# A change to a kernel

A Trainium2 kernel in raw Bass for eight cores. Each change is traced through the code before it is run; then its result is given, and at the end why.

## The inputs

From the reference program:

~~~python
kernel_name = 'mk_seq_postln_d1_jaxref_1024_6d8f92'
def setup_inputs(seed: int = 0):
    np.random.seed(seed)
    _w = jnp.asarray
    def _L0_attn_setup():
        import jax, jax.numpy as jnp
        import numpy as np
        import math
        B, S, DM, H = (4, 4096, 1024, 16)
        HD = DM // H
        key = jax.random.key(seed)
        ks = jax.random.split(key, 5)
        def xavier(k, shape):
            bound = math.sqrt(6.0 / (shape[0] + shape[1]))
            return jax.random.uniform(k, shape, jnp.float32, -bound, bound)
        return {'x': jax.random.normal(ks[0], (B, S, DM), jnp.float32), 'Wq': xavier(ks[1], (DM, DM)), 'Wk': xavier(ks[2], (DM, DM)), 'Wv': xavier(ks[3], (DM, DM)), 'Wfc': xavier(ks[4], (DM, DM))}
    _L0_attn_in = _L0_attn_setup()
    def _L0_ffn_setup():
        import jax, jax.numpy as jnp
        import numpy as np
        B, S, DIM = (4, 4096, 1024)
        BASE_COUPLING = 0.1
        NUM_CYCLES = 3
        def _gelu(x):
            return jax.nn.gelu(x, approximate=False)
        def _coupling_net(h, w1, b1, w2, b2, w3, b3, w4, b4):
            h = _gelu(h @ w1 + b1)
            h = _gelu(h @ w2 + b2)
            h = _gelu(h @ w3 + b3)
            return jax.nn.sigmoid(h @ w4 + b4)
        def _global_net(h, w1, b1, w2, b2, w3, b3):
            h = _gelu(h @ w1 + b1)
            h = _gelu(h @ w2 + b2)
            return jax.nn.sigmoid(h @ w3 + b3)
        def _twist(x):
            o_r, o_i, p_r, p_i = jnp.split(x, 4, axis=-1)
            return jnp.concatenate([p_r, -p_i, -o_r, o_i], axis=-1)
        key = jax.random.key(seed)
        ks = jax.random.split(key, 9)
        d = DIM
        def w(k, fan_in, fan_out):
            return jax.random.normal(k, (fan_in, fan_out), dtype=jnp.float32) / np.sqrt(fan_in).astype(np.float32)
        inp = {'x': jax.random.normal(ks[0], (B, S, d), dtype=jnp.float32)}
        cn_dims = [(d, d), (d, d // 2), (d // 2, d // 4), (d // 4, 1)]
        for i, (a, b) in enumerate(cn_dims):
            inp[f'cn_w{i + 1}'] = w(ks[1 + i], a, b)
            inp[f'cn_b{i + 1}'] = jnp.zeros((b,), dtype=jnp.float32)
        gc_dims = [(d, d // 2), (d // 2, d // 4), (d // 4, 1)]
        for i, (a, b) in enumerate(gc_dims):
            inp[f'gc_w{i + 1}'] = w(ks[5 + i], a, b)
            inp[f'gc_b{i + 1}'] = jnp.zeros((b,), dtype=jnp.float32)
        inp['adaptive_range'] = jnp.full((1,), 0.2, dtype=jnp.float32)
        return inp
    _L0_ffn_in = _L0_ffn_setup()
    _d = {
        "L0_attn_x": _L0_attn_in["x"],
        "L0_attn_Wq": _L0_attn_in["Wq"],
        "L0_attn_Wk": _L0_attn_in["Wk"],
        "L0_attn_Wv": _L0_attn_in["Wv"],
        "L0_attn_Wfc": _L0_attn_in["Wfc"],
        "L0_ffn_cn_w1": _L0_ffn_in["cn_w1"],
        "L0_ffn_cn_b1": _L0_ffn_in["cn_b1"],
        "L0_ffn_cn_w2": _L0_ffn_in["cn_w2"],
        "L0_ffn_cn_b2": _L0_ffn_in["cn_b2"],
        "L0_ffn_cn_w3": _L0_ffn_in["cn_w3"],
        "L0_ffn_cn_b3": _L0_ffn_in["cn_b3"],
        "L0_ffn_cn_w4": _L0_ffn_in["cn_w4"],
        "L0_ffn_cn_b4": _L0_ffn_in["cn_b4"],
        "L0_ffn_gc_w1": _L0_ffn_in["gc_w1"],
        "L0_ffn_gc_b1": _L0_ffn_in["gc_b1"],
        "L0_ffn_gc_w2": _L0_ffn_in["gc_w2"],
        "L0_ffn_gc_b2": _L0_ffn_in["gc_b2"],
        "L0_ffn_gc_w3": _L0_ffn_in["gc_w3"],
        "L0_ffn_gc_b3": _L0_ffn_in["gc_b3"],
        "L0_ffn_adaptive_range": _L0_ffn_in["adaptive_range"],
    }
    _x0 = _d["L0_attn_x"]
    _d["L0_attn_x"] = jax.random.normal(jax.random.fold_in(jax.random.key(seed), 1), (16, 2048, 1024), dtype=_x0.dtype)
    del _x0
    return _d
~~~

## The kernel

This version passes the check below. Parts that the changes do not touch are left out, as marked.

~~~python
import numpy as np
from contextlib import ExitStack
import concourse.bass as bass
import concourse.mybir as mybir
from concourse.bass_utils import run_bass_kernel_spmd
F32 = mybir.dt.float32
BF16 = mybir.dt.bfloat16
AF = mybir.ActivationFunctionType
ALU = mybir.AluOpType
AX = mybir.AxisListType
NCORES = 8
NTOK = 4096
D = 1024
NB = 8
NU = 128
NT = 32
LN_EPS = 1e-5
# ... lines 18 to 27 left out
IDX = {}
def add_dense(kind, a, c, slot=None):
    IDX[(kind, a, c)] = len(DENSE)
# ... lines 31 to 33 left out
def plan():
    f = 0
    for t in range(NSLOT):
        p, r = t % 16, t // 16
        if t >= LAG_FC and (t - LAG_FC) % 4 == 0 and (t - LAG_FC) // 4 < NT:
# ... lines 39 to 41 left out
        elif r < NB and p in QKV_ORD:
            for ch in (2 * QKV_ORD[p], 2 * QKV_ORD[p] + 1):
                add_dense("VQK"[ch // 8], r, ch % 8, t)
        elif r == NB and p in QKV_ORD:
# ... lines 46 to 48 left out
    for n in range(1, NB):
# ... lines 50 to 52 left out
N_ATT_DENSE = IDX[("Y", 1, 0)]
EVN, ADDN, BANK, PREV = [], [], [], []
_last = {}
for _i, (_k, _a, _c) in enumerate(DENSE):
    EVN.append((EVN[-1] if EVN else 0) + (0 if _k == "FC" else 1))
# ... lines 58 to 62 left out
def build_nc():
    nc = bass.Bass("TRN2", target_bir_lowering=False)
    es = ExitStack()
    def din(name, shape):
        return nc.dram_tensor(name, shape, F32, kind="ExternalInput")
    dxT = din("xT", [NB, 128, 4096])
# ... lines 69 to 73 left out
    dw4 = din("w4", [128, 256])
# ... lines 75 to 81 left out
    dout = nc.dram_tensor("out", [NTOK, D], F32, kind="ExternalOutput")
    sD_ = nc.dram_tensor("s_scr", [NT, 128, D], F32, kind="Internal")
    x1D = nc.dram_tensor("x1_scr", [NT, 128, D], BF16, kind="Internal")
    gD = nc.dram_tensor("g_scr", [NB, 1536], F32, kind="Internal")
    vD = nc.dram_tensor("v_scr", [2, 512, D], BF16, kind="Internal")
    BASE = (nc.sbuf_base + 63) // 64 * 64
    def at(name, cols, dtype, o):
        t = nc.alloc_sbuf_tensor_at(name, [128, cols], dtype, offset=BASE + o)
        assert BASE + o + cols * mybir.dt.size(dtype) <= nc.sbuf_top, name
        return t
# ... lines 92 to 118 left out
    w4 = at("w4", 256, BF16, 18432)
# ... lines 120 to 122 left out
    gcol = [at("gcol%d" % i, 12, F32, 29696 + 64 * i) for i in range(2)]
    coef = [at("coef%d" % i, 20, F32, 29824 + 128 * i) for i in range(2)]
    ctmp = at("ctmp", 128, F32, 30080)
    yY = [at("Y0", 4096, F32, 147712), at("Y1", 4096, F32, 98304)]
    zZ = [at("Z0", 4096, F32, 81920), at("Z1", 4096, F32, 114688)]
    h1 = [at("h1%d" % i, 4096, BF16, 131072 + 8192 * i) for i in range(2)]
    h2 = at("h2", 2048, BF16, 164096)
    h3 = at("h3", 1024, BF16, 168192)
    th = at("th", 512, F32, 170240)
    tmp = [at("tmp%d" % i, 512, F32, 172288 + 2048 * i) for i in range(4)]
    tmv = [at("tmv%d" % i, 512, F32, o) for i, o in enumerate((207104, 30720))]
    A1 = [at("A1%d" % i, 512, F32, o) for i, o in enumerate(
        (18944, 20992, 23040, 25088, 27136, 61440, 63488, 205056))]
# ... lines 136 to 141 stand in the diff
        co[0] += (cols * mybir.dt.size(dtype) + 31) // 32 * 32
        return t
    pk = col("pk_sb", 24, F32)
    st = col("st", NT * 12, F32)
    ag = col("ag", NT * 2, F32)
    rs = col("rs", NT, F32)
    vt = col("vt", 4, F32)
    red = col("red", NT * 8, F32)
    mhalf = col("mhalf", 4, F32)
    cc = col("cc", 8, F32)
# ... lines 152 to 158 left out
    S = [bank("S0"), bank("S1")]
    TB = bank("T")
    AVB = bank("AV")
    XB = bank("X")
    DB = [bank("D0"), bank("D1"), bank("D2")]
    L2B = [S[0], S[1], TB, AVB]
    L3B = [XB, DB[2]]
    TBh = TB[:, :].bitcast(BF16)
    XBh = XB[:, :].bitcast(BF16)
    def sem(name):
# ... lines 169 to 176 stand in the diff
    sNM, sRC, sNORM, sAVo, sADD, sBN, sAG, sXB, sRED, sG, sM, sV, sA, sFN, sCO, sWN, sGC, sMB, sB = (
# ... lines 178 to 183 stand in the diff
    dMK, dID, dPK, dW1, dW2, dG, dGs = (sem(n) for n in ("dMK", "dID", "dPK", "dW1", "dW2", "dG", "dGs"))
    B1C, B2C, B3C, GB1, GB2 = 0, 8, 12, 15, 19
    def tensor_program(te):
        def scores(u):
            b, uu = divmod(u, 16)
            if u == 0:
                te.wait_ge(dMK, 32)
            if uu % 8 == 0:
                te.wait_ge(dQK[uu // 8], (96, 64)[uu // 8] * (b + 1))
            if u >= 2:
                te.wait_ge(sEXP, u - 1)
            for g in range(4):
                o = uu * 512 + g
                mm = te.matmul(S[u % 2][:, g * 128:(g + 1) * 128],
                               bass.AP(QX, o, [[8192, 72], [4, 128]]),
                               bass.AP(KX, o, [[8192, 72], [4, 128]]),
                               start=True, stop=True)
            mm.then_inc(sS, 1)
        def transposes(u):
# ... lines 203 to 207 left out
            for g in range(4):
                mm = te.transpose(TBh[:, g * 128:(g + 1) * 128],
                                  Pn[u % 3][:, g * 128:(g + 1) * 128], ident[:, :])
            mm.then_inc(sT, 1)
        def weighted_sum(u):
# ... lines 213 to 221 left out
            for g in range(4):
                mm = te.matmul(AVB[:, g * 128:(g + 1) * 128],
# ... lines 224 to 226 left out
            mm.then_inc(sAV, 1)
        def x1_transposes(j):
# ... lines 229 to 231 left out
            for k in range(8):
                mm = te.transpose(XBh[:, k * 128:(k + 1) * 128],
                                  x1b[j % 2][:, k * 128:(k + 1) * 128], ident[:, :])
            mm.then_inc(sX, 1)
        def dense(i):
            kind, a, c = DENSE[i]
            if PREV[i] is not None:
                te.wait_ge(sEV, EVN[PREV[i]])
                if ADDN[PREV[i]]:
                    te.wait_ge(sADD, ADDN[PREV[i]])
            if c == 0:
# ... lines 243 to 255 left out
                if kind == "Z" and a == 0:
                    te.wait_ge(sWN, 1)
            out = DB[BANK[i]][:, :]
            for k in range(8):
# ... lines 260 to 265 left out
                else:
                    if kind == "Z" and k < 4:
                        l = w1n[:, k * 1024 + c * 128: k * 1024 + c * 128 + 128]
                    else:
                        w = {"Q": wq, "K": wk, "Y": w1, "Z": w1}[kind]
                        kk = k - 4 if kind == "Z" else k
                        l = w[:, kk * 1024 + c * 128: kk * 1024 + c * 128 + 128]
                    r = xT[a % 2][:, k * 512:(k + 1) * 512]
                mm = te.matmul(out, l, r, start=(k == 0), stop=(k == 7))
            mm.then_inc(sDN, 1)
        def layer2(q, ks):
# ... lines 277 to 288 left out
            for k in ks:
                if c == 0:
                    te.wait_ge(sHA, 8 * n + k + 1)
                else:
                    te.wait_ge(sHB, 16 * n + 8 * (c - 1) + k + 1)
                for m in range(4):
                    mm = te.matmul(L2B[m][:, :], w2[:, k * 512 + m * 128: k * 512 + m * 128 + 128],
                                   h1[q % 2][:, k * 512:(k + 1) * 512],
                                   start=(k == 0), stop=(k == 7))
            if ks[-1] == 7:
                mm.then_inc(sL2, 1)
        def layer3(q):
            if q == 0:
                te.wait_ge(sXe, NT)
                te.wait_ge(sEV, EVN[N_ATT_DENSE - 1])
                te.wait_ge(sADD, 2 * NT)
            else:
                te.wait_ge(sTH, q)
            for k in range(4):
                te.wait_ge(sH2, 4 * q + k + 1)
                for m in range(2):
                    mm = te.matmul(L3B[m][:, :], w3[:, k * 256 + m * 128: k * 256 + m * 128 + 128],
                                   h2[:, k * 512:(k + 1) * 512], start=(k == 0), stop=(k == 3))
            mm.then_inc(sL3, 1)
        def layer4(q):
            te.wait_ge(sH3, 2 * q + 2)
            for k in range(2):
# ... lines 316 to 321 stand in the diff
            for m in range(4):
                for k in range(8):
                    mm = te.matmul(S[0][:, m * 2: m * 2 + 2], gw1[:, k * 512 + m * 128: k * 512 + m * 128 + 128],
                                   gc[:, k * 2: k * 2 + 2], start=(k == 0), stop=(k == 7))
            mm.then_inc(sGP, 1)
        def global2():
            te.wait_ge(sGA, 1)
            for m in range(2):
                for k in range(4):
                    mm = te.matmul(S[1][:, m * 2: m * 2 + 2], gw2[:, k * 256 + m * 128: k * 256 + m * 128 + 128],
                                   gh1[:, k * 2: k * 2 + 2], start=(k == 0), stop=(k == 3))
            mm.then_inc(sGP, 1)
        def global3():
            te.wait_ge(sGA, 2)
            for k in range(2):
                mm = te.matmul(TB[:, 0:2], gw3[:, k * 128:(k + 1) * 128], gh2[:, k * 2: k * 2 + 2],
                               start=(k == 0), stop=(k == 1))
            mm.then_inc(sGP, 1)
        for t in range(NSLOT):
# ... lines 341 to 355 left out
            if t >= LAG_X and (t - LAG_X) % 4 == 0 and (t - LAG_X) // 4 < NT:
                x1_transposes((t - LAG_X) // 4)
        for n in range(NB):
            q = 3 * n
            f = [IDX[("YZ"[i // 8], n + 1, i % 8)] for i in range(16)] if n + 1 < NB else []
            if n > 0:
                for i in f[0:1]:
                    dense(i)
                layer3(q)
# ... lines 365 to 370 stand in the diff
            else:
                dense(f[1])
                layer3(q)
                dense(f[2])
                global1()
                dense(f[3])
                global2()
                layer4(q)
                global3()
                dense(f[4])
                dense(f[5])
                f = f[6:]
            layer2(q + 1, range(0, 4))
            for i in f[0:1]:
                dense(i)
            layer2(q + 1, range(4, 8))
            for i in f[1:2]:
                dense(i)
            layer3(q + 1)
# ... lines 390 to 395 stand in the diff
            for i in f[6:7]:
                dense(i)
            layer2(q + 2, range(3, 6))
            for i in f[7:8]:
                dense(i)
            layer2(q + 2, range(6, 8))
            for i in f[8:9]:
                dense(i)
# ... lines 404 to 410 stand in the diff
        def exps(u):
            a.wait_ge(sNM, u + 1)
            if u >= 2:
                a.wait_ge(sNORM, u - 1)
            for g in range(4):
                j = (u % 3) * 4 + g
                ins = a.activation(Pe[u % 2][:, g * 128:(g + 1) * 128], S[u % 2][:, g * 128:(g + 1) * 128],
                                   AF.Exp, bias=nm[:, j:j + 1], scale=1.0, accum_out=ls[:, j:j + 1])
            ins.then_inc(sEXP, 1)
        def evict(i):
            kind, b, c = DENSE[i]
            src = DB[BANK[i]][:, :]
            a.wait_ge(sDN, i + 1)
            if kind == "V":
# ... lines 425 to 427 left out
                a.activation(Vs[v % 2][:, (c % 2) * 512: (c % 2) * 512 + 512], src, AF.Copy).then_inc(sEV, 1)
            elif kind == "Q":
                if c == 0 and b >= 1:
                    a.wait_ge(dQK[1], 64 * b)
                a.activation(bass.AP(Qs, c * 32, [[4096, 128], [256, 16], [1, 32]]),
                             src.rearrange("p (u t) -> p u t", u=16), AF.Copy, scale=0.125).then_inc(sEV, 1)
            elif kind == "K":
                a.activation(bass.AP(Ks, c * 32, [[4096, 128], [256, 16], [1, 32]]),
                             src.rearrange("p (u t) -> p u t", u=16), AF.Copy).then_inc(sEV, 1)
            else:
                if b == 0 and kind == "Z":
                    a.wait_ge(dQK[1], 64 * NB)
                if b == 1:
                    a.wait_ge(sS, NU)
                if b >= 2:
                    a.wait_ge(sA, 16 * (b - 1))
                dst = (yY if kind == "Y" else zZ)[b % 2]
                a.activation(dst[:, c * 512:(c + 1) * 512], src, AF.Copy).then_inc(sEV, 1)
        def evict_pt(u):
            a.wait_ge(sT, u + 1)
            if u >= 2:
                a.wait_ge(sAV, u - 1)
            a.activation(PT[u % 2][:, :], TBh[:, 0:512], AF.Copy).then_inc(sPT, 1)
        def evict_even(u):
            j = u // 4
            a.wait_ge(sAV, u + 1)
            if u % 4 == 0 and j >= 4:
                a.wait_ge(sDN, IDX[("FC", j - 4, 1)] + 1)
            a.activation(bass.AP(attT, (j % 4) * 1024 + (u % 4) * 32, [[4096, 64], [8, 4], [128, 8], [1, 8]]),
                         bass.AP(AVB, 0, [[512, 64], [128, 4], [8, 8], [1, 8]]), AF.Copy).then_inc(sAVe, 1)
        def evict_x1(j):
            a.wait_ge(sX, j + 1)
# ... lines 460 to 463 left out
        def gelu_first(n, k):
            q = 3 * n
            a.wait_ge(sEV, EVN[IDX[("Y", n, k)]])
            if q >= 2:
                a.wait_ge(sL2, q - 1)
            else:
                a.wait_ge(sAV, NU)
            a.activation(h1[q % 2][:, k * 512:(k + 1) * 512], yY[n % 2][:, k * 512:(k + 1) * 512],
                         AF.Gelu, bias=pk[:, B1C + k:B1C + k + 1]).then_inc(sHA, 1)
        def gelu_next(q, k):
            n, c = divmod(q, 3)
            u = 16 * n + 8 * (c - 1) + k
            a.wait_ge(sA, u + 1)
            if q >= 2:
                a.wait_ge(sL2, q - 1)
            src = A1[k] if c == 1 else tmp[k % 4]
            a.activation(h1[q % 2][:, k * 512:(k + 1) * 512], src[:, :], AF.Gelu, bias=pk[:, B1C + k:B1C + k + 1]).then_inc(sHB, 1)
        def gelu2(q):
            a.wait_ge(sL2, q + 1)
            if q >= 1:
                a.wait_ge(sL3, q)
            for m in range(4):
                a.activation(h2[:, m * 512:(m + 1) * 512], L2B[m][:, :], AF.Gelu,
                             bias=pk[:, B2C + m:B2C + m + 1]).then_inc(sH2, 1)
        def gelu3(q):
# ... lines 489 to 494 stand in the diff
        def tanh(q):
            a.wait_ge(sL4, q + 1)
            if q >= 1:
                a.wait_ge(sG, q)
# ... lines 499 to 504 stand in the diff
            a.wait_ge(sCF, n + 1)
            a.wait_ge(dSL[j % 3], 16 * (j // 3 + 1))
            if j >= 3:
                a.wait_ge(dO[j % 3], 32 * (j // 3))
            a.activation(oT[j % 3][:, 0:512], sL[j % 3][:, 0:512], AF.Identity,
                         bias=cf[:, 12 + i:13 + i], scale=cf[:, i:i + 1])
            a.activation(oT[j % 3][:, 512:1024], sL[j % 3][:, 512:1024], AF.Identity,
                         bias=cf[:, 16 + i:17 + i], scale=cf[:, i:i + 1]).then_inc(sFA, 1)
        def gelu_global(out, src, w, colbase):
            for m in range(w):
                ins = a.activation(out[:, m * 2:m * 2 + 2], src[:, m * 2:m * 2 + 2], AF.Gelu,
                                   bias=pk[:, colbase + m:colbase + m + 1])
            ins.then_inc(sGA, 1)
        for t in range(NSLOT):
# ... lines 519 to 536 left out
            if t >= LAG_X and (t - LAG_X) % 4 == 0 and (t - LAG_X) // 4 < NT:
                evict_x1((t - LAG_X) // 4)
        for n in range(NB):
            q = 3 * n
            f = [IDX[("YZ"[i // 8], n + 1, i % 8)] for i in range(16)] if n + 1 < NB else []
            prev = [4 * (n - 1) + i for i in range(3)] if n > 0 else []
            more = n + 1 < NB
            if n > 0:
# ... lines 545 to 549 left out
                tanh(q)
# ... lines 551 to 559 left out
            else:
# ... lines 561 to 564 left out
                a.wait_ge(sGP, 1)
                gelu_global(gh1, S[0], 4, GB1)
                evict(f[3])
                a.wait_ge(sGP, 2)
                gelu_global(gh2, S[1], 2, GB2)
                tanh(q)
                a.wait_ge(sGP, 3)
                a.activation(gth[:, :], TB[:, 0:2], AF.Tanh, bias=cc[:, 1:2], scale=0.5).then_inc(sGA, 1)
# ... lines 573 to 583 left out
            if n >= 2:
                final_a(4 * (n - 2) + 3)
            gelu2(q + 1)
            for i in f[1:2]:
                evict(i)
            gelu3(q + 1)
            for i in f[2:3]:
                evict(i)
            tanh(q + 1)
# ... lines 593 to 598 stand in the diff
                gelu_first(n + 1, 3)
            gelu_next(q + 2, 0)
            for i in f[4:5]:
                evict(i)
            gelu_next(q + 2, 1)
            gelu_next(q + 2, 2)
            for i in f[5:6]:
                evict(i)
            gelu_next(q + 2, 3)
# ... lines 608 to 615 left out
            gelu_next(q + 2, 6)
            if more:
                gelu_first(n + 1, 6)
            gelu_next(q + 2, 7)
            for i in f[7:8]:
                evict(i)
            if more:
                gelu_first(n + 1, 7)
            gelu2(q + 2)
# ... lines 625 to 640 stand in the diff
            if u >= 3:
                v.wait_ge(sEXP, u - 2)
            j = (u % 3) * 4
            v.tensor_reduce(nm[:, j:j + 4], S[u % 2][:, :].rearrange("p (g t) -> p g t", g=4),
                            AX.X, ALU.max, negate=True).then_inc(sNM, 1)
        def normalise(u):
            j = (u % 3) * 4
            v.wait_ge(sEXP, u + 1)
            v.reciprocal(rl[:, j:j + 4], ls[:, j:j + 4]).then_inc(sRC, 1)
            v.wait_ge(sRC, u + 1)
            if u >= 3:
                v.wait_ge(sT, u - 2)
            v.tensor_tensor(Pn[u % 3][:, :].rearrange("p (g t) -> p g t", g=4),
                            Pe[u % 2][:, :].rearrange("p (g t) -> p g t", g=4),
                            bass.AP(rl, j, [[12, 128], [1, 4], [0, 128]]), ALU.mult).then_inc(sNORM, 1)
        def evict_odd(u):
            j = u // 4
            v.wait_ge(sAVe, u + 1)
            if u % 4 == 0 and j >= 4:
                v.wait_ge(sDN, IDX[("FC", j - 4, 1)] + 1)
            v.tensor_copy(bass.AP(attT, 64 * 4096 + (j % 4) * 1024 + (u % 4) * 32,
                                  [[4096, 64], [8, 4], [128, 8], [1, 8]]),
                          bass.AP(AVB, 64, [[512, 64], [128, 4], [8, 8], [1, 8]])).then_inc(sAVo, 1)
        def residual(i):
            _, j, h = DENSE[i]
            v.wait_ge(sDN, i + 1)
# ... lines 667 to 670 left out
            v.tensor_tensor(sT_[j % 2][:, h * 512:(h + 1) * 512], DB[BANK[i]][:, :],
                            xr[j % 2][:, h * 512:(h + 1) * 512], ALU.add).then_inc(sADD, 1)
# ... lines 673 to 679 left out
        def x1_bf(j):
            v.wait_ge(sRS, j + 1)
            if j >= 2:
                v.wait_ge(sX, j - 1)
            v.tensor_scalar(x1b[j % 2][:, :], sT_[j % 2][:, :], ag[:, j * 2:j * 2 + 1], rs[:, j:j + 1],
                            ALU.subtract, ALU.mult).then_inc(sXB, 1)
        def token_sum(j):
            v.wait_ge(sXe, j + 1)
            v.tensor_reduce(red[:, j * 8:j * 8 + 8], x1T[j % 2][:, :].rearrange("p (k t) -> p k t", k=8),
                            AX.X, ALU.add).then_inc(sRED, 1)
        def coupling(q):
            n, c = divmod(q, 3)
            v.wait_ge(sTH, q + 1)
            if n >= 2 and c == 0:
                v.wait_ge(dGs, 16 * (n - 1))
            v.tensor_scalar(G[n % 2][:, c * 512:(c + 1) * 512], th[:, :], cc[:, 3:4],
                            cc[:, 4 + n // 4:5 + n // 4], ALU.mult, ALU.add).then_inc(sG, 1)
        def cycle_two(n):
            g1 = G[n % 2][:, 0:512]
            y, z = yY[n % 2], zZ[n % 2]
            v.wait_ge(sG, 3 * n + 1)
            v.wait_ge(sEV, EVN[IDX[("Z", n, 7)]])
            if n >= 1:
                v.wait_ge(sHB, 16 * n)
            for k in range(9):
                if k < 8:
                    if k >= 4:
                        v.wait_ge(sA, 16 * n + k - 3)
                    v.tensor_tensor(tmp[k % 4][:, :], z[:, k * 512:(k + 1) * 512], g1, ALU.mult).then_inc(sM, 1)
                if k >= 1:
                    v.wait_ge(sM, 16 * n + k)
                    v.tensor_tensor(A1[k - 1][:, :], tmp[(k - 1) % 4][:, :],
                                    y[:, (k - 1) * 512:k * 512], ALU.add).then_inc(sA, 1)
        def second_product(n, ks):
            g1 = G[n % 2][:, 0:512]
            y, z = yY[n % 2], zZ[n % 2]
            for k in list(ks) + [ks[-1] + 1]:
                if k in ks:
                    if 8 * n + k >= 2:
                        v.wait_ge(sB, 8 * n + k - 1)
                    v.tensor_tensor(tmv[k % 2][:, :], y[:, k * 512:(k + 1) * 512], g1, ALU.mult).then_inc(sMB, 1)
                if k - 1 in ks:
                    v.wait_ge(sMB, 8 * n + k)
                    v.wait_ge(sM, 16 * n + 8)
                    v.tensor_tensor(z[:, (k - 1) * 512:k * 512], z[:, (k - 1) * 512:k * 512],
                                    tmv[(k - 1) % 2][:, :], ALU.subtract).then_inc(sB, 1)
        def cycle_three(n):
            g2 = G[n % 2][:, 512:1024]
# ... lines 728 to 730 left out
            for k in range(9):
                if k < 8:
                    if k < 4:
                        v.wait_ge(sA, u0)
# ... lines 735 to 737 left out
                    v.tensor_tensor(tmp[k % 4][:, :], z[:, k * 512:(k + 1) * 512], g2, ALU.mult).then_inc(sM, 1)
                if k >= 1:
                    v.wait_ge(sM, u0 + k)
                    v.tensor_tensor(tmp[(k - 1) % 4][:, :], tmp[(k - 1) % 4][:, :],
                                    A1[k - 1][:, :], ALU.add).then_inc(sA, 1)
        def final_v(j):
            n, i = divmod(j, 4)
            cf = coef[n % 2]
            v.wait_ge(sFA, j + 1)
            o, s = oT[j % 3], sL[j % 3]
            v.scalar_tensor_tensor(o[:, 0:512], s[:, 512:1024], cf[:, 4 + i:5 + i], o[:, 0:512],
                                   ALU.mult, ALU.add)
            v.scalar_tensor_tensor(o[:, 512:1024], s[:, 0:512], cf[:, 8 + i:9 + i], o[:, 512:1024],
                                   ALU.mult, ALU.add).then_inc(sFN, 1)
        v.wait_ge(dPK, 16)
        v.tensor_scalar(cc[:, 0:1], pk[:, 14:15], 0.5, None, ALU.mult)
        v.tensor_scalar(cc[:, 1:2], pk[:, 21:22], 0.5, None, ALU.mult)
        v.tensor_scalar(cc[:, 2:3], pk[:, 22:23], 0.7, None, ALU.mult)
        v.tensor_scalar(cc[:, 3:4], pk[:, 22:23], 0.3, None, ALU.mult).then_inc(sCO, 1)
        for t in range(NSLOT):
# ... lines 758 to 769 left out
            if fc:
                statistics(DENSE[fc[0]][1])
            jx = t - LAG_FC - 1
            if jx >= 0 and jx % 4 == 0 and jx // 4 < NT:
                x1_bf(jx // 4)
            jr = t - LAG_X - 1
            if jr >= 0 and jr % 4 == 0 and jr // 4 < NT:
                token_sum(jr // 4)
            if t == 126:
# ... lines 779 to 784 stand in the diff
        v.wait_ge(sRED, NT + 1)
        v.tensor_scalar(bass.AP(gc, 0, [[16, 128], [1, 2], [2, 8]]),
                        bass.AP(gsum, 0, [[16, 128], [8, 2], [1, 8]]),
                        1.0 / 2048.0, None, ALU.mult).then_inc(sGC, 1)
        v.wait_ge(sGA, 3)
        v.wait_ge(sCO, 1)
        v.tensor_scalar(cc[:, 4:6], gth[:, :], cc[:, 2:3], 0.1, ALU.mult, ALU.add).then_inc(sCO, 1)
        v.wait_ge(sCO, 2)
        for n in range(NB):
# ... lines 794 to 811 stand in the diff
                g.wait_ge(sDN, IDX[("K", b - 2, 7)] + 1)
            g.dma_start(xT[b % 2][:, :], dxT.ap()[b]).then_inc(dXT[b % 2], 16)
        def rstd(j):
            g.wait_ge(sAG, j + 1)
            g.tensor_scalar(vt[:, 0:1], ag[:, j * 2 + 1:j * 2 + 2], LN_EPS, None, ALU.add)
            g.drain()
            g.tensor_tensor(rs[:, j:j + 1], vt[:, 0:1], mhalf[:, 0:1], ALU.pow).then_inc(sRS, 1)
        def coefficients(n):
            cf, gg = coef[n % 2], gcol[n % 2]
            g1, g2, g3 = gg[:, 0:4], gg[:, 4:8], gg[:, 8:12]
            r = rs[:, 4 * n:4 * n + 4]
            def w(i):
                return ctmp[:, 4 * i:4 * i + 4]
            def stc(o):
                return bass.AP(st, 48 * n + o, [[NT * 12, 128], [12, 4]])
            def agc(o):
                return bass.AP(ag, 8 * n + o, [[NT * 2, 128], [2, 4]])
            g.wait_ge(sAG, 4 * n + 4)
# ... lines 830 to 888 stand in the diff
        g.dma_start(wk[:, :], dwk.ap()).then_inc(dWA[2], 16)
        load_x(1)
        g.dma_start(QX[64:72, :], dmu.ap()).then_inc(dMK, 16)
        g.dma_start(KX[64:72, :], dmw.ap()).then_inc(dMK, 16)
        g.dma_start(ident[:, :], did.ap()).then_inc(dID, 16)
        g.dma_start(wfc[:, :], dwfc.ap()).then_inc(dWA[3], 16)
        g.memset(mhalf[:, :], -0.5)
        g.memset(V2[0][:, 4096:4160], 0.0)
        g.memset(V2[1][:, 4096:4160], 0.0).then_inc(sPAD, 1)
        g.drain()
        for t in range(NSLOT):
            if t % 16 == 0 and 2 <= t // 16 + 1 < NB:
                load_x(t // 16 + 1)
            if t == 118:
                g.wait_ge(sDN, IDX[("V", NB - 1, 7)] + 1)
                g.dma_start(w1[:, :], dw1.ap()).then_inc(dW1, 16)
            if t == 127:
                g.wait_ge(sDN, IDX[("K", NB - 1, 7)] + 1)
                g.dma_start(w2[:, :], dw2.ap()).then_inc(dW2, 16)
                g.dma_start(w3[:, :], dw3.ap()).then_inc(dW2, 16)
                g.dma_start(w4[:, :], dw4.ap()).then_inc(dW2, 16)
# ... lines 910 to 913 left out
            if jf >= 0 and jf % 4 == 0 and jf // 4 < NT:
                rstd(jf // 4)
        for n in range(NB):
            coefficients(n)
    def sync_program(s):
# ... lines 919 to 922 left out
        def store_v(v):
            b, tt = divmod(v, 4)
            s.wait_ge(sEV, EVN[IDX[("V", b, 2 * tt + 1)]])
            if b >= 2 and tt == 0:
                s.wait_ge(dVl[b % 2], 256 * (b // 2))
            for i in range(4):
                row = (b % 2) * 512 + (tt * 4 + i) * 4
                s.dma_start(bass.AP(vD, row * D, [[64 * D, 8], [D, 4], [1, D]]),
                            Vs[v % 2][i * 32:(i + 1) * 32, :]).then_inc(dVs[v % 2], 16)
        def gather_v(b):
            s.wait_ge(dVs[0], 128 * (b + 1))
            s.wait_ge(dVs[1], 128 * (b + 1))
            if b >= 2:
                s.wait_ge(sAV, 16 * (b - 1))
            for h in range(16):
                s.dma_start(bass.AP(V2[b % 2], h * 8 * 4160, [[4160, 8], [64, 64], [1, 64]]),
                            bass.AP(vD, (b % 2) * 512 * D + (2 * (h % 8) + h // 8) * 64, [[64 * D, 8], [D, 64], [1, 64]])
                            ).then_inc(dVl[b % 2], 16)
        def shuffle(src, dst, half, c0=0, nc_=8):
            for par in range(2):
                s.dma_start(bass.AP(dst, half * 4096 + par * 256 + c0 * 32, [[8192, 64], [512, 8], [1, nc_ * 32]]),
                            bass.AP(src, par * 64 * 4096 + half * 2048 + c0 * 32,
                                    [[4096, 64], [256, 8], [1, nc_ * 32]])
                            ).then_inc(dQK[half], 16)
        def load_x1(n):
            b = IDX[("Z", n - 2, 7)] if n >= 2 else IDX[("K", 6 + n, 7)]
            s.wait_ge(sDN, b + 1)
            s.wait_ge(dX1[0], 32 * (n + 1))
            s.wait_ge(dX1[1], 32 * (n + 1))
            for i in range(4):
                s.dma_start(bass.AP(xT[n % 2], i * 128, [[4096, 128], [512, 8], [1, 128]]),
                            bass.AP(x1D, (4 * n + i) * 128 * D, [[D, 128], [128, 8], [1, 128]])
                            ).then_inc(dX1L[n % 2], 16)
        def load_s(j):
            if j >= 3:
                s.wait_ge(sFN, j - 2)
            else:
                s.wait_ge(sXB, NT)
                s.wait_ge(dSst[0], 16 * (NT // 2))
                s.wait_ge(dSst[1], 16 * (NT // 2))
            s.dma_start(sL[j % 3][:, :], sD_.ap()[j]).then_inc(dSL[j % 3], 16)
        def store_out(j):
            s.wait_ge(sFN, j + 1)
            s.dma_start(dout.ap()[j * 128:(j + 1) * 128, 768:1024], oT[j % 3][:, 0:256]).then_inc(dO[j % 3], 16)
            s.dma_start(dout.ap()[j * 128:(j + 1) * 128, 0:768], oT[j % 3][:, 256:1024]).then_inc(dO[j % 3], 16)
        def gather_g(n):
            s.wait_ge(sG, 3 * n + 3)
            if n >= 2:
                s.wait_ge(sCF, n - 1)
            s.dma_start(gD.ap()[n:n + 1, :], G[n % 2][0:1, :]).then_inc(dGs, 16)
            s.wait_ge(dGs, 16 * (n + 1))
            s.dma_start(gcol[n % 2][:, :], bass.AP(gD, n * 1536, [[1, 128], [128, 12]]),
                        allow_slow_non_contiguous=True).then_inc(dG, 16)
# ... lines 976 to 978 left out
        for t in range(NSLOT):
            p, b = t % 16, t // 16
            if b < NB and p in (1, 2, 4, 5):
                store_v(4 * b + (1, 2, 4, 5).index(p))
            if b < NB and p == 6:
                gather_v(b)
            if 1 <= b <= NB and p == 2:
                s.wait_ge(sS, 16 * (b - 1))
                shuffle(Qs, QX, 1)
                shuffle(Ks, KX, 1)
            if b < NB and p == 10:
                s.wait_ge(sEV, EVN[IDX[("Q", b, 7)]])
                if b >= 1:
                    s.wait_ge(sS, 16 * (b - 1) + 8)
                shuffle(Qs, QX, 0)
            if b < NB and p == 13:
                s.wait_ge(sEV, EVN[IDX[("K", b, 3)]])
                if b >= 1:
                    s.wait_ge(sS, 16 * (b - 1) + 8)
                shuffle(Ks, KX, 0, 0, 4)
            if b < NB and p == 15:
                s.wait_ge(sEV, EVN[IDX[("K", b, 7)]])
                shuffle(Ks, KX, 0, 4, 4)
            jf = t - LAG_FC - 1
            if jf >= 0 and jf % 4 == 0 and jf // 4 < NT:
                j = jf // 4
                s.wait_ge(sADD, 2 * j + 2)
                s.dma_start(sD_.ap()[j], sT_[j % 2][:, :]).then_inc(dSst[j % 2], 16)
                if j + 2 < NT:
                    load_xr(j + 2)
            jx = t - LAG_X - 1
            if jx >= 0 and jx % 4 == 0 and jx // 4 < NT:
                j = jx // 4
                s.wait_ge(sXe, j + 1)
                s.dma_start(x1D.ap()[j], x1T[j % 2][:, :]).then_inc(dX1[j % 2], 16)
            if t == 113:
# ... lines 1015 to 1021 stand in the diff
                j = 4 * (n - 1)
                if n >= 2:
                    load_s(j)
                    load_s(j + 1)
                    store_out(j - 1)
                else:
                    load_s(j)
                    load_s(j + 1)
                load_s(j + 2)
                store_out(j)
                load_s(j + 3)
# ... lines 1033 to 1050 stand in the diff
            tensor_program(te)
        @block.scalar
        def _(a):
            scalar_program(a)
        @block.vector
        def _(v):
            vector_program(v)
        @block.gpsimd
        def _(g):
# ... lines 1060 to 1066 left out
def kernel(**inputs):
# ... lines 1068 to 1084 left out
    com = {
# ... lines 1086 to 1088 left out
        "w3": kmajor(f("L0_ffn_cn_w3")), "w4": kmajor(np.repeat(f("L0_ffn_cn_w4"), 128, axis=1)),
# ... lines 1090 to 1098 left out
    for c in range(NCORES):
# ... lines 1100 to 1102 left out
        m["xT"] = np.ascontiguousarray(
            xc.reshape(NB, 16, 4, 8, 8, 128).transpose(0, 5, 4, 1, 3, 2).reshape(NB, 128, 4096))
# ... lines 1105 to 1110 left out
~~~

## The check

Each version is built for the chip and then run in the instruction-level simulator with its race detector on. The run must end, and the outputs must be finite and agree with the reference within bounds. A version can fail by a data race, a semaphore race, a deadlock, NaN or inf, wrong values, a read of memory that it has not written, or a refusal by the build. The simulator fills memory that was never written with NaN and refuses most reads of bytes that still belong to an earlier tile.

## Change 1, to the kernel above

~~~diff
--- before.py
+++ after.py
@@ -136,6 +136,9 @@
     G = [at("G%d" % i, 1536, F32, 49152 + 6144 * i) for i in range(2)]
     sL = [at("sL%d" % i, 1024, F32, 180480 + 4096 * i) for i in range(3)]
     oT = [at("oT%d" % i, 1024, F32, 192768 + 4096 * i) for i in range(3)]
+    sZ = [at("sZ%d" % i, 1024, F32, 147712 + 4096 * i) for i in range(4)]
+    oZ = [at("oZ%d" % i, 1024, F32, 81920 + 4096 * i) for i in range(4)]
+    thc = at("thc", 12, F32, 30592)
     co = [209152]
     def col(name, cols, dtype):
         t = at(name, cols, dtype, co[0])
@@ -169,8 +172,8 @@
         return es.enter_context(nc.semaphore(name))
     def sems(name, k):
         return [sem(name + str(i)) for i in range(k)]
-    sDN, sS, sT, sAV, sX, sL2, sL3, sL4, sGP = (
-        sem(n) for n in ("sDN", "sS", "sT", "sAV", "sX", "sL2", "sL3", "sL4", "sGP"))
+    sDN, sS, sT, sAV, sX, sL2, sL3, sL4, sGP, sCL = (
+        sem(n) for n in ("sDN", "sS", "sT", "sAV", "sX", "sL2", "sL3", "sL4", "sGP", "sCL"))
     sEXP, sEV, sPT, sAVe, sXe, sHA, sHB, sH2, sH3, sTH, sFA, sGA = (
         sem(n) for n in ("sEXP", "sEV", "sPT", "sAVe", "sXe", "sHA", "sHB", "sH2", "sH3",
                          "sTH", "sFA", "sGA"))
@@ -178,6 +181,7 @@
         sem(n) for n in ("sNM", "sRC", "sNORM", "sAVo", "sADD", "sBN", "sAG", "sXB", "sRED",
                          "sG", "sM", "sV", "sA", "sFN", "sCO", "sWN", "sGC", "sMB", "sB"))
     sRS, sCF, sPAD = sem("sRS"), sem("sCF"), sem("sPAD")
+    sTC, sGZ, dSZ, dOZ = sem("sTC"), sem("sGZ"), sems("dSZ", 4), sem("dOZ")
     dXT, dWA, dQK, dVs, dVl = sems("dXT", 2), sems("dWA", 4), sems("dQK", 2), sems("dVs", 2), sems("dVl", 2)
     dXR, dSst, dX1, dX1L = sems("dXR", 2), sems("dSst", 2), sems("dX1", 2), sems("dX1L", 2)
     dSL, dO = sems("dSL", 3), sems("dO", 3)
@@ -316,6 +320,16 @@
                 mm = te.matmul(XB[:, :], w4[:, k * 128:(k + 1) * 128], h3[:, k * 512:(k + 1) * 512],
                                start=(k == 0), stop=(k == 1))
             mm.then_inc(sL4, 1)
+        def columns(c):
+            if c == 0:
+                te.wait_ge(sEV, EVN[IDX[("Z", NB - 1, 7)]])
+            te.wait_ge(sH3, 2 * (3 * NB - 3 + c) + 2)
+            for i in range(4):
+                for k in range(2):
+                    mm = te.matmul(DB[0][:, c * 8 + i * 2: c * 8 + i * 2 + 2],
+                                   h3[:, k * 512 + i * 128: k * 512 + i * 128 + 128],
+                                   w4[:, k * 128: k * 128 + 2], start=(k == 0), stop=(k == 1))
+            mm.then_inc(sCL, 1)
         def global1():
             te.wait_ge(sGC, 1)
             te.wait_ge(sH2, 4)
@@ -365,6 +379,8 @@
                 for i in f[1:2]:
                     dense(i)
                 layer4(q)
+                if n + 1 == NB:
+                    columns(0)
                 for i in f[2:5]:
                     dense(i)
                 f = f[5:]
@@ -390,6 +406,8 @@
             for i in f[2:3]:
                 dense(i)
             layer4(q + 1)
+            if n + 1 == NB:
+                columns(1)
             for i in f[3:6]:
                 dense(i)
             layer2(q + 2, range(0, 3))
@@ -404,7 +422,9 @@
             layer3(q + 2)
             if n + 1 < NB:
                 layer2(q + 3, range(8))
-            layer4(q + 2)
+                layer4(q + 2)
+            else:
+                columns(2)
             for i in f[9:11]:
                 dense(i)
     def scalar_program(a):
@@ -489,6 +509,8 @@
             a.wait_ge(sL3, q + 1)
             if q >= 1:
                 a.wait_ge(sL4, q)
+            if q > 3 * NB - 3:
+                a.wait_ge(sCL, q - (3 * NB - 3))
             for m in range(2):
                 a.activation(h3[:, m * 512:(m + 1) * 512], L3B[m][:, :], AF.Gelu,
                              bias=pk[:, B3C + m:B3C + m + 1]).then_inc(sH3, 1)
@@ -499,6 +521,20 @@
             if q == 0:
                 a.wait_ge(sCO, 1)
             a.activation(th[:, :], XB[:, :], AF.Tanh, bias=cc[:, 0:1], scale=0.5).then_inc(sTH, 1)
+        def tanh_columns(c0, c1):
+            a.wait_ge(sCL, c1)
+            a.activation(thc[:, c0 * 4:c1 * 4], bass.AP(DB[0], c0 * 8, [[512, 128], [2, (c1 - c0) * 4]]),
+                         AF.Tanh, bias=cc[:, 0:1], scale=0.5).then_inc(sTC, 1)
+        def final_a_last(i):
+            cf = coef[(NB - 1) % 2]
+            if i == 0:
+                a.wait_ge(sCF, NB)
+                a.wait_ge(sM, 16 * (NB - 1))
+            a.wait_ge(dSZ[i], 16)
+            a.activation(oZ[i][:, 0:512], sZ[i][:, 0:512], AF.Identity,
+                         bias=cf[:, 12 + i:13 + i], scale=cf[:, i:i + 1])
+            a.activation(oZ[i][:, 512:1024], sZ[i][:, 512:1024], AF.Identity,
+                         bias=cf[:, 16 + i:17 + i], scale=cf[:, i:i + 1]).then_inc(sFA, 1)
         def final_a(j):
             n, i = divmod(j, 4)
             cf = coef[n % 2]
@@ -593,6 +629,10 @@
             if more:
                 for k in range(3):
                     gelu_first(n + 1, k)
+            else:
+                final_a(4 * (n - 1))
+                final_a(4 * (n - 1) + 1)
+                tanh_columns(0, 2)
             for i in f[3:4]:
                 evict(i)
             if more:
@@ -625,16 +665,18 @@
             for i in f[8:9]:
                 evict(i)
             gelu3(q + 2)
-            for j in prev:
-                final_a(j)
             if more:
+                for j in prev:
+                    final_a(j)
                 gelu2(q + 3)
-            tanh(q + 2)
+                tanh(q + 2)
             for i in f[9:11]:
                 evict(i)
+        tanh_columns(2, 3)
+        final_a(4 * (NB - 2) + 2)
         final_a(4 * (NB - 2) + 3)
         for i in range(4):
-            final_a(4 * (NB - 1) + i)
+            final_a_last(i)
     def vector_program(v):
         def negmax(u):
             v.wait_ge(sS, u + 1)
@@ -779,6 +821,20 @@
                 v.wait_ge(dW1, 16)
                 v.wait_ge(sDN, IDX[("Q", NB - 1, 7)] + 1)
                 v.tensor_scalar(w1n[:, :], w1[:, 4096:8192], -1.0, None, ALU.mult).then_inc(sWN, 1)
+        def coupling_columns(c0, c1):
+            v.wait_ge(sTC, 1 + c0 // 2)
+            if c0 == 0:
+                v.wait_ge(sCF, NB - 2)
+            v.tensor_scalar(gcol[(NB - 1) % 2][:, c0 * 4:c1 * 4], thc[:, c0 * 4:c1 * 4], cc[:, 3:4],
+                            cc[:, 4 + (NB - 1) // 4:5 + (NB - 1) // 4], ALU.mult, ALU.add).then_inc(sGZ, 1)
+        def final_v_last(i):
+            cf = coef[(NB - 1) % 2]
+            v.wait_ge(sFA, 4 * (NB - 1) + i + 1)
+            o, s = oZ[i], sZ[i]
+            v.scalar_tensor_tensor(o[:, 0:512], s[:, 512:1024], cf[:, 4 + i:5 + i], o[:, 0:512],
+                                   ALU.mult, ALU.add)
+            v.scalar_tensor_tensor(o[:, 512:1024], s[:, 0:512], cf[:, 8 + i:9 + i], o[:, 512:1024],
+                                   ALU.mult, ALU.add).then_inc(sFN, 1)
         v.wait_ge(sRED, NT)
         v.tensor_reduce(gsum[:, :], bass.AP(red, 0, [[NT * 8, 128], [128, 2], [1, 8], [8, 16]]),
                         AX.X, ALU.add).then_inc(sRED, 1)
@@ -794,18 +850,25 @@
             coupling(3 * n)
             cycle_two(n)
             second_product(n, [0, 1, 2])
-            if n >= 2:
+            if 2 <= n < NB - 1:
                 final_v(4 * (n - 2) + 3)
             second_product(n, [3, 4, 5, 6, 7])
             coupling(3 * n + 1)
             cycle_three(n)
-            if n > 0:
-                for i in range(3):
-                    final_v(4 * (n - 1) + i)
-            coupling(3 * n + 2)
+            if n + 1 < NB:
+                if n > 0:
+                    for i in range(3):
+                        final_v(4 * (n - 1) + i)
+                coupling(3 * n + 2)
+        coupling_columns(0, 2)
+        final_v(4 * (NB - 3) + 3)
+        final_v(4 * (NB - 2))
+        final_v(4 * (NB - 2) + 1)
+        coupling_columns(2, 3)
+        final_v(4 * (NB - 2) + 2)
         final_v(4 * (NB - 2) + 3)
         for i in range(4):
-            final_v(4 * (NB - 1) + i)
+            final_v_last(i)
     def gpsimd_program(g):
         def load_x(b):
             if b >= 2:
@@ -830,59 +893,64 @@
             g.tensor_tensor(w(0), stc(7), stc(10), ALU.add)
             g.tensor_tensor(w(1), stc(1), stc(4), ALU.add)
             g.tensor_tensor(w(2), r, r, ALU.mult)
+            g.tensor_tensor(w(6), r, agc(0), ALU.mult)
             g.drain()
             g.tensor_tensor(w(3), w(0), w(1), ALU.subtract)
             g.tensor_tensor(w(4), w(2), agc(1), ALU.mult)
             g.drain()
             g.tensor_tensor(w(5), w(3), r, ALU.mult)
-            g.wait_ge(dG, 16 * (n + 1))
-            g.tensor_tensor(w(6), g1, g2, ALU.mult)
-            g.tensor_tensor(w(7), g1, g2, ALU.add)
-            g.drain()
-            g.tensor_scalar(w(8), w(6), -1.0, 1.0, ALU.mult, ALU.add)
-            g.tensor_tensor(w(9), g3, w(7), ALU.mult)
+            g.drain()
             g.tensor_scalar(w(10), w(5), 0.25, None, ALU.mult)
             g.drain()
-            g.tensor_tensor(w(11), g3, w(8), ALU.mult)
-            g.tensor_tensor(w(12), w(8), w(9), ALU.subtract)
-            g.drain()
-            g.tensor_tensor(w(13), w(7), w(11), ALU.add)
-            g.tensor_scalar(w(14), w(12), 1.0, None, ALU.add)
-            g.drain()
-            g.tensor_tensor(w(15), w(13), w(10), ALU.mult)
-            g.tensor_tensor(w(16), w(14), w(14), ALU.mult)
-            g.tensor_tensor(w(17), w(13), w(13), ALU.mult)
-            g.drain()
-            g.tensor_tensor(w(18), w(16), w(17), ALU.add)
-            g.tensor_tensor(w(19), w(15), w(15), ALU.mult)
-            g.drain()
-            g.tensor_tensor(w(20), w(18), w(4), ALU.mult)
-            g.drain()
-            g.tensor_tensor(w(21), w(20), w(19), ALU.subtract)
-            g.drain()
-            g.tensor_scalar(w(22), w(21), 0.0, LN_EPS, ALU.max, ALU.add)
-            g.drain()
-            g.tensor_tensor(w(23), w(22), mhalf[:, :], ALU.pow)
-            g.drain()
-            g.tensor_tensor(w(24), r, w(23), ALU.mult)
-            g.tensor_tensor(w(25), w(15), w(23), ALU.mult)
+            g.tensor_tensor(w(11), w(10), w(10), ALU.mult)
+            g.drain()
+            g.tensor_tensor(w(12), w(4), w(11), ALU.subtract)
+            if n + 1 < NB:
+                g.wait_ge(dG, 16 * (n + 1))
+            else:
+                g.wait_ge(sGZ, 1)
+            g.tensor_tensor(w(7), g1, g2, ALU.mult)
+            g.tensor_tensor(w(8), g1, g2, ALU.add)
+            g.drain()
+            g.tensor_scalar(w(9), w(7), -1.0, 1.0, ALU.mult, ALU.add)
+            g.tensor_scalar(w(13), w(7), -1.0, 2.0, ALU.mult, ALU.add)
+            g.drain()
+            if n + 1 == NB:
+                g.wait_ge(sGZ, 2)
+            g.tensor_tensor(w(14), g3, w(8), ALU.mult)
+            g.tensor_tensor(w(15), g3, w(9), ALU.mult)
+            g.drain()
+            g.tensor_tensor(w(16), w(13), w(14), ALU.subtract)
+            g.tensor_tensor(w(17), w(8), w(15), ALU.add)
+            g.drain()
+            g.tensor_tensor(w(18), w(16), w(16), ALU.mult)
+            g.tensor_tensor(w(19), w(17), w(17), ALU.mult)
+            g.tensor_tensor(w(26), w(16), w(17), ALU.add)
+            g.tensor_tensor(w(27), w(17), w(16), ALU.subtract)
+            g.drain()
+            g.tensor_tensor(w(18), w(18), w(4), ALU.mult)
+            g.tensor_tensor(w(19), w(19), w(12), ALU.mult)
+            g.tensor_tensor(w(20), w(16), r, ALU.mult)
+            g.tensor_tensor(w(21), w(17), r, ALU.mult)
+            g.tensor_tensor(w(28), w(17), w(10), ALU.mult)
+            g.drain()
+            g.tensor_tensor(w(18), w(18), w(19), ALU.add)
+            g.tensor_tensor(w(26), w(26), w(6), ALU.mult)
+            g.tensor_tensor(w(27), w(27), w(6), ALU.mult)
+            g.drain()
+            g.tensor_scalar(w(18), w(18), 0.0, LN_EPS, ALU.max, ALU.add)
+            g.tensor_tensor(w(26), w(26), w(28), ALU.add)
+            g.tensor_tensor(w(24), w(27), w(28), ALU.subtract)
+            g.tensor_scalar(w(22), w(21), -1.0, None, ALU.mult)
+            g.drain()
+            g.tensor_scalar(w(23), w(26), -1.0, None, ALU.mult)
+            g.tensor_tensor(w(25), w(18), mhalf[:, :], ALU.pow)
             g.drain()
             if n >= 2:
                 g.wait_ge(sFN, 4 * (n - 1))
-            g.tensor_tensor(cf[:, 0:4], w(14), w(24), ALU.mult)
-            g.tensor_tensor(cf[:, 4:8], w(13), w(24), ALU.mult)
-            g.drain()
-            g.tensor_scalar(cf[:, 8:12], cf[:, 4:8], -1.0, None, ALU.mult)
-            g.tensor_tensor(w(26), cf[:, 0:4], cf[:, 4:8], ALU.add)
-            g.tensor_tensor(w(27), cf[:, 4:8], cf[:, 0:4], ALU.subtract)
-            g.drain()
-            g.tensor_tensor(w(28), w(26), agc(0), ALU.mult)
-            g.tensor_tensor(w(29), w(27), agc(0), ALU.mult)
-            g.drain()
-            g.tensor_tensor(w(30), w(28), w(25), ALU.add)
-            g.tensor_tensor(cf[:, 16:20], w(29), w(25), ALU.subtract)
-            g.drain()
-            g.tensor_scalar(cf[:, 12:16], w(30), -1.0, None, ALU.mult).then_inc(sCF, 1)
+            g.tensor_tensor(cf[:, :].rearrange("p (a b) -> p a b", a=5),
+                            bass.AP(ctmp, 80, [[128, 128], [4, 5], [1, 4]]),
+                            bass.AP(ctmp, 100, [[128, 128], [0, 5], [1, 4]]), ALU.mult).then_inc(sCF, 1)
         load_x(0)
         g.dma_start(wv[:, :], dwv.ap()).then_inc(dWA[0], 16)
         g.dma_start(wq[:, :], dwq.ap()).then_inc(dWA[1], 16)
@@ -1015,7 +1083,7 @@
                 load_x1(0)
             if t == 128:
                 load_x1(1)
-        for n in range(NB):
+        for n in range(NB - 1):
             if n + 2 < NB:
                 load_x1(n + 2)
             if n > 0:
@@ -1033,18 +1101,28 @@
                 store_out(j + 1)
                 store_out(j + 2)
             gather_g(n)
-        j = 4 * (NB - 1)
+        j = 4 * (NB - 2)
         load_s(j)
         load_s(j + 1)
+        s.wait_ge(sA, 16 * (NB - 2) + 8)
+        s.wait_ge(sHA, 8 * (NB - 1))
+        s.wait_ge(sMB, 8 * (NB - 1))
+        for i in range(4):
+            s.dma_start(sZ[i][:, :], sD_.ap()[j + 4 + i]).then_inc(dSZ[i], 16)
         store_out(j - 1)
         load_s(j + 2)
         store_out(j)
         load_s(j + 3)
-        store_out(j + 1)
-        store_out(j + 2)
-        store_out(j + 3)
+        for i in range(1, 4):
+            store_out(j + i)
+        for i in range(4):
+            s.wait_ge(sFN, j + 5 + i)
+            r0 = (j + 4 + i) * 128
+            s.dma_start(dout.ap()[r0:r0 + 128, 768:1024], oZ[i][:, 0:256]).then_inc(dOZ, 16)
+            s.dma_start(dout.ap()[r0:r0 + 128, 0:768], oZ[i][:, 256:1024]).then_inc(dOZ, 16)
         for i in range(3):
-            s.wait_ge(dO[i], 32 * len(range(i, NT, 3)))
+            s.wait_ge(dO[i], 32 * len(range(i, j + 4, 3)))
+        s.wait_ge(dOZ, 128)
     with nc.Block() as block:
         @block.tensor
         def _(te):
~~~

### Trace

1. The hunks, in order.
- Allocations: `sZ` (4 x 4096 B from 147712), `oZ` (4 x 4096 B from 81920), `thc` (48 B at 30592).
- Semaphores: sCL, sTC, sGZ, dSZ[4], dOZ.
- TensorE: `columns(c)` into `DB[0]`, placed after layer4(21) and layer4(22), and in place of layer4(23).
- ScalarE: `gelu3` gains a sCL wait. `tanh_columns` and `final_a_last` are new, tanh(23) is gone, and the final_a calls move at n=7.
- VectorE: `coupling_columns` and `final_v_last` are new, coupling(23) is gone, and final_v(23..27) move later.
- GpSimd: the algebra of `coefficients` is rewritten over `ctmp` slots 0 to 28.
- Sync: the loop stops at n=6, so gather_g(7) is gone. The tail loads `sZ` and stores `oZ`.

2. Space. `ctmp` covers 30080 to 30592, `thc` 30592 to 30640, and tmv[1] starts at 30720, so `thc` is free of both. `sZ` covers 147712 to 164096, exactly Y0, and h2 starts at 164096. `oZ` covers 81920 to 98304, exactly Z0. Block 7 uses yY[1] and zZ[1], so block 6 is the last owner of both regions.

3. Does the DMA into `sZ` overrun a reader of Y0? Block 6 reads y in three places. gelu_first(6,k) brings sHA to 56, and the wait is `8 * (NB - 1)` = 56. The adds of cycle_two(6) bring sA to 16*6+8 = 104, and the wait is 104. second_product(6) brings sMB to 56, and the wait is 56. The evictions that wrote Y0 precede gelu_first. All three readers are covered.

4. Does `oZ` overrun Z0? The last readers are the products of cycle_three(6), with sM = 16*7 = 112. `a.wait_ge(sM, 16 * (NB - 1))` is 112, standing before i=0 and so before the later i on the same queue. second_product(6) wrote z earlier on VectorE. The wait that makes cycle_three see those writes is probably in left-out lines 728 to 730, and they are not edited.

5. PSUM in `columns`. Each pair k=0,1 starts and stops before the next pair opens. By the Trainium skill's PSUM page, a later first_mm clears bits, not data, so finished columns survive. `DB[0]` was last used by a dense block. columns(0) waits for `EVN[IDX[("Z", NB - 1, 7)]]`, the last eviction, and the FC readers were awaited at layer3(0) through sADD. L3B uses DB[2] and XB, other banks.

6. Could columns(2) write `DB[0]` while tanh_columns(0, 2) reads it? columns(2) waits for sH3 >= 2*23+2 = 48. The 48th increment is in gelu3(23), which ScalarE issues after tanh_columns(0, 2). The skill's PSUM page calls the ScalarE queue strict FIFO, and the increment fires at completion of the later activation. The read is over by then. In the other direction, the tanh waits for sCL >= 2, after columns(1).

7. h3 reuse. gelu3(22) waits for sL4 >= 22 and sCL >= 1; gelu3(23) for sL4 >= 23 and sCL >= 2. layer4(22) supplies 23 and columns(1) supplies 2. Nothing asks for sL4 = 24, sTH = 24 or sG = 24 any more: layer3(23) needs sTH 23, and gather_g(6) needs sG 21.

8. Shapes and indexing. lhsT is h3 [128, 128], rhs is w4 [128, 2], and the output is 128 tokens by 2 equal columns, since w4 was repeated 128 times on the host. The tanh reads offset c*8 + 2*i, giving thc[c*4+i]. The old gather read gD at c*512 + i*128 + p into column c*4+i. That is the same order; the bias, scale and `cc[:, 5:6]` (7//4 = 1) also match.

9. gcol[1]. coefficients(5) was its last reader, and `v.wait_ge(sCF, NB - 2)` is 6, after coefficients(5). The DMA of gather_g(5) was awaited inside that same call. GpSimd reads g1 and g2 after sGZ 1 and g3 after sGZ 2, the second write touching columns 8 to 11 alone.

10. Algebra. Let A = 2 - g1g2 - g3(g1+g2), which is slot 16 and the old slot 14. Let B = g1+g2+g3(1-g1g2), slot 17 and the old 13. The old variance was (A²+B²)·w4 - (B·w10)². The new one is A²·w4 + B²·(w4 - w10²), equal. Slots 20 to 24 hold Ar, Br, -Br, -((A+B)·r·mean + B·w10) and (B-A)·r·mean - B·w10. Times slot 25, these are the five old groups. Offset 80 is slot 20, offset 100 slot 25, and the output view is [128, 5, 4].

11. Drains. Slot 5 is drained before 10, 10 before 11, 11 before 12. Slots 26 and 27 are drained before their products with slot 6, and 28 before its use. Slots 23 and 25 are drained before the last multiply. The next block rewrites slot 20 only after many drains. coef[1] is rewritten after sFN 24, when final_v(20..23) are done.

12. Counts for the final tiles. ScalarE issues 23, 24, 25, 26, 27, then 28 to 31, so sFA equals j+1 throughout. VectorE issues 23, 24, 25, 26, 27, 28 to 31, so sFN also equals j+1. load_s(24) needs sFN 22, load_s(25) 23, both from block 6. final_a(24) needs dO[0] >= 256 (store 21) and sCF 7; final_a(25) needs dO[1] >= 256 (store 22). Both stores are in the sync loop's n=6.

13. Is there a cycle? At n=7 ScalarE holds at final_a(24), final_a(25) and tanh_columns before gelu_next(23,0). None of these needs cycle_three(7): sCF 7 needs gather_g(6), which needs coupling(20), and sCL 2 needs gelu3(22). VectorE then finishes cycle_three(7), and coupling_columns(0, 2) finds sTC 1. final_v(23) lets sync run store_out(23) and load_s(26), and final_a(26) follows tanh_columns(2, 3). load_s(27) needs sFN 25. coefficients(7) needs sGZ 2 and sFN 24, neither waiting on sCF 8. The chain ends.

14. Tail. Each dSZ[i] serves a single DMA, awaited at 16. The s_scr rows were complete before the first load_s. final_v_last brings sFN to 29+i, matching `j + 5 + i`. dOZ receives 8 x 16 = 128, awaited in full. dO waits count tiles 0 to 27.

15. Weighing. No fault was found in ordering, counts, indices or algebra. The riskiest access is the reuse of Y0 by the `sZ` loads, closed by the waits on sA 104, sHA 56 and sMB 56; next is `DB[0]`, closed by sH3 48 behind the tanh. The forecast is a pass, with residual doubt over the left-out lines.

Verdict before the run: it passes the check (chance of passing: 88 in 100).

### Result

The version passed the check. It also gave the right result on a Trainium2 chip.

## Why change 1 passed

A near version failed with a data race:

~~~text
RaceCondition: Single-core race (core 0)
WRITE(tmp3_102) without proper synchronization with prior op WRITE(thc_129) which is Activation instruction #1525, but this WRITE is only synchronized with Activation instructions through #1520.
Prior Instruction I-11488 : ACT Activation out=[dt.float32@thc_129_set:[[12, 128], [1, 8]]] in=[dt.float32@D0_set:[[512, 128], [2, 8]], dt.float32@cc_137_set:[[8, 128], [1, 1]], 0.5, 0] func=ActivationFunctionType.Tanh  update:S[sTC]++1
[cut]
~~~

From that version to this one:

~~~diff
--- before.py
+++ after.py
@@ -139,5 +139,5 @@
     sZ = [at("sZ%d" % i, 1024, F32, 147712 + 4096 * i) for i in range(4)]
     oZ = [at("oZ%d" % i, 1024, F32, 81920 + 4096 * i) for i in range(4)]
-    thc = at("thc", 12, F32, 179840)
+    thc = at("thc", 12, F32, 30592)
     co = [209152]
     def col(name, cols, dtype):
~~~

The added scratch `thc` is written by ScalarE in `tanh_columns(0, 2)` while VectorE may still be inside `cycle_three(7)`. No printed line makes VectorE wait for that tanh before its first writes to the four `tmp` buffers in `cycle_three(7)`; its first wait on sTC is in `coupling_columns`, after `cycle_three`. So the 48 bytes of `thc` must belong to no buffer in use then.

The line that keeps this right is `thc = at("thc", 12, F32, 30592)`. `ctmp` ends at 30080 + 512 = 30592, `thc` ends at 30640, and the second `tmv` starts at 30720.

In the near version `thc` sat at 179840 to 179888. The fourth `tmp` starts at 172288 + 3*2048 = 178432 and ends at 180480, so `thc` lay inside it. The message names this pair: WRITE(tmp3_102) against the WRITE(thc_129) of Activation #1525, `I-11488`, whose output [1, 8] and input D0 fit `tanh_columns(0, 2)`. VectorE was ordered only through #1520. The tmp3 write is likely a product or sum of `cycle_three(7)`; the message does not say which.

The deciding rule comes from the code and the message: accesses of two engines, at least one of them a write, to two names at overlapping addresses need a semaphore order. Moving `thc` removes the overlap, so no order is needed.

The trace in hindsight. The forecast was right. Step 2 decided it: `ctmp` to 30592, `thc` to 30640, tmv[1] from 30720, which is the fact that separates this version from the near one. It compared `thc` only with those two neighbours; the buffers in left-out lines stayed unchecked. Step 4 rested on the left-out lines of `cycle_three` for the order of the z writes; the passing run settles that doubt for the checker, and the chip run gave the right result. The doubts on the Y0 reuse (sA 104, sHA 56, sMB 56) and on `DB[0]` (sH3 48) are settled too.

To carry over. When a change places a new scratch buffer at a fixed address, compute the byte range of every buffer around it and ask which engine writes those during its life. If the engines meet only at a later semaphore, the ranges must be disjoint.
